# A change to a kernel

A Trainium2 kernel in raw Bass. Each change is traced through the code before it is run; then its result is given, and at the end why.

## The inputs

The reference program's inputs, by name, type and shape:

~~~text
x: float32 [4, 512, 512]
itok_BxS_13_99985: int32 [4, 512]
ctx_2048: float32 [4, 512, 512]
L0_attn_Wq: float32 [512, 512]
L0_attn_Wk: float32 [512, 512]
L0_attn_Wv: float32 [512, 512]
L0_attn_Wo: float32 [512, 512]
L0_ffn_w_gate: float32 [512, 2048]
L0_ffn_w_up: float32 [512, 2048]
L0_ffn_w_down: float32 [2048, 512]
~~~

## The kernel

This version passes the check below. Parts that the changes do not touch are left out, as marked.

~~~python
from contextlib import ExitStack
import concourse.bass as bass
from concourse import mybir
F32 = mybir.dt.float32
F32R = mybir.dt.float32r
BF16 = mybir.dt.bfloat16
F16 = mybir.dt.float16
I32 = mybir.dt.int32
ALU = mybir.AluOpType
ACT = mybir.ActivationFunctionType
AX = mybir.AxisListType
P = 128
HEADS = 16
EPS = 1e-5
NEG = -3.0e38
def wait_apart(eng, passed, waits):
# ... lines 17 to 22 stand in the diff
    for n in range(first, last):
        k, i, j = chain[n]
        ins = pe.matmul(out, a(k, i), b(k, j), start=(n == 0), stop=(n == len(chain) - 1))
    return ins
def attention(nc, w_dram, w_split, stacks, ident, idx_all, x_t, x_raw, s_xraw, x_rows,
              sorted_rows, s_sc, route, context, scratch, B, T, D):
    KT = D // P
    NB = T // P
    HD = D // HEADS
    SLOTS = P // HD
    HPT = P // HD
    NM = D // P
    UPH = NB - 1
    UPM = HPT * UPH
    UPB = NM * UPM
    AHEAD_S, AHEAD_MAX, AHEAD_HI, AHEAD_LO, AHEAD_V = 3, 2, -1, -1, -2
    RP = 4
    scale = 1.0 / float(T) ** 0.5
    wh, wl = w_split
    with ExitStack() as ctx:
        def sb(name, shape, dt):
            return ctx.enter_context(nc.sbuf_tensor(name, shape, dt))
        def sem(name):
# ... lines 46 to 52 stand in the diff
        V0, V1, V2, ONE, VW = HD, 2 * HD, 0, 3 * HD, 3 * HD + 2
# ... lines 54 to 66 stand in the diff
        ones_bf = sb("ones_bf", [P, P], BF16)
        smax = sb("smax", [P, NB, HEADS], F32)
        nmax = sb("nmax", [P, NB, HEADS], F32)
        rsum = sb("rsum", [P, NB, HEADS], F32)
        c_up = sb("c_up", [P, NB, HEADS], F32)
        n_up = sb("n_up", [P, NB, HEADS], F32)
        den = sb("den", [P, NB, HEADS], F32)
        den2 = sb("den2", [P, NB, HEADS], F32)
        rinv = sb("rinv", [P, NB, HEADS], F32)
        z = [sb(f"z{i}", [P, D], F32) for i in range(NB)]
        s_pad = sem("s_pad")
        def quarters(t):
            return t.rearrange("p (k n) -> p k n", k=KT)
        head, rest = slice(0, P), slice(P, D)
        v_raw = [probs[k][:, :] for k in range(KT)]
        wo_raw = [z[k][:, :] for k in range(KT)]
        qk_raw = [quarters(z[0][:, :]), quarters(z[1][:, :]),
                  quarters(o_raw[:, 0:NB - 1, :, :].rearrange("p r h d -> p (r h d)")),
                  quarters(v_tail[:, :, :].rearrange("p r d -> p (r d)"))]
        s_x0 = [sem(f"s_x0{k}") for k in range(KT)]
        s_wqk = [sem(f"s_wqk{i}") for i in range(4)]
        s_wv, s_wo_in = sem("s_wv"), sem("s_wo_in")
        s_wh, s_wl = sem("s_wh"), sem("s_wl")
        s_woh, s_wol = sem("s_woh"), sem("s_wol")
        s_id = sem("s_id")
        s_last = sem("s_last")
        s_issued = sem("s_issued")
        root_of_one = sb("root_of_one", [P, 1], F32)
        issued = sb("issued", [P, 1], F32)
        ln = LayerNorm(nc, ctx, "ln1", D)
        bank = [ctx.enter_context(nc.psum_tensor(f"bank{i}", [P, 512], F32)) for i in range(8)]
        S, TP, OB, PJ = bank[0:3], bank[3:5], bank[5:7], bank[7]
        VB, OT, WB = bank[0:4], bank[5:7], (bank[4], bank[7])
        SF = [(bank[3], bank[5], bank[6])] + [(bank[3],) * 3] * (B - 1)
# ... lines 101 to 171 left out
        ALONE = HEADS - 1
        def sum_parts(eng, side, b, c):
            part = [o_part[c % 2][:, :, i:i + HD] for i in (V0, V1, V2)]
            n = 3 * (b if side else b * ALONE + c)
            eng.wait_ge(s_oe, b * HEADS + c + 1)
# ... lines 177 to 179 left out
            eng.tensor_tensor(o_raw[:, :, c, :], part[0], part[1], ALU.add).then_inc(s_os[side], 1)
        def norm_heads(eng, side, b, m):
# ... lines 182 to 191 left out
            above = c_up[:, 0:NB - 1, hs].unsqueeze(3).broadcast_to([P, NB - 1, HPT, HD])
            link(eng.tensor_tensor(den[:, :, hs], c_up[:, :, hs], n_up[:, :, hs], ALU.mult))
            if side == 1:
                link(eng.tensor_tensor(o_tmp[side][:, :, :, :], tail, above, ALU.mult))
                sum_parts(eng, side, b, HEADS - 1)
# ... lines 197 to 205 left out
            link(eng.tensor_tensor(o_raw[:, 0:NB - 1, hs, :], o_raw[:, 0:NB - 1, hs, :], o_tmp[side][:, :, :, :],
                                   ALU.add))
            ins = eng.tensor_tensor(o_raw[:, :, hs, :], o_raw[:, :, hs, :],
                                    rinv[:, :, hs].unsqueeze(3).broadcast_to([P, NB, HPT, HD]), ALU.mult)
# ... lines 210 to 212 left out
        block = ctx.enter_context(nc.Block())
# ... lines 214 to 219 left out
        def _(pool):
# ... lines 221 to 224 left out
            def v_last(b, j):
                pool.wait_ge(s_v1, b * NB + j + 1)
                pool.tensor_tensor(v3[:, j, :, V2:V2 + HD], v_rest[j % 2][:, :].rearrange("p (h d) -> p h d", d=HD),
                                   v3[:, j, :, V1:V1 + HD], ALU.subtract).then_inc(s_v2, 1)
# ... lines 229 to 244 left out
            pool.affine_select(out=mask[:, T - P:T], in_=mask[:, T - P:T], compare_op=ALU.is_ge, fill=0.0,
# ... lines 246 to 259 left out
            for b in range(B):
# ... lines 261 to 279 left out
                def place(r):
                    wait_apart(pool, ln.s_passed[1],
                               [(s_x1, b * NB + r + 1) if b < LAST or r < NB - 1 else (s_last, 1)])
                    pool.indirect_dma_start(sorted_rows, bass.IndirectOffsetOnAxis(idx_all[:, b * NB + r:b * NB + r + 1], 0),
# ... lines 284 to 295 left out
        def _(sp):
# ... lines 297 to 304 left out
            def stack_in(b, g):
# ... lines 306 to 308 left out
                order = (0, 1, 0, 1) if side == 0 else (0, 0, 1, 1)
                for slot, half in enumerate(order):
                    sp.dma_start(stack[side][m % 2][slot * HD:(slot + 1) * HD, :, :].bitcast(F32),
                                 scratch[side][half].rearrange("(h r) t -> r h t", r=HD)).then_inc(s_st[side], 16)
# ... lines 313 to 358 left out
        def _(pe):
# ... lines 360 to 385 left out
            def transposes(b, u):
# ... lines 387 to 390 left out
                for j in range(places_of(rows)[1] // P):
                    ins = pe.transpose(TP[u % TR][:, j * P:(j + 1) * P], probs[u % RP][:, j * P:(j + 1) * P],
                                       ident[:, :])
                ins.then_inc(s_T, 1)
            def values(b, u):
                m, h, rows = units[u]
                c = m * HPT + h
                if u % UPH == 0 and c >= OR:
                    pe.wait_ge(s_oe, b * HEADS + c - OR + 1)
                pe.wait_ge(s_lo, b * UPB + u + 1)
                for r, place in places_of(rows)[0]:
                    out = OB[c % OR][:, r * VW:(r + 1) * VW]
                    chain = [(j, half, at) for j in range(r + 1) for half, at in ((0, V2), (1, V0))]
                    for n, (j, half, at) in enumerate(chain):
                        p = (pt_hi, pt_lo)[half][u % RP][:, place + j * P:place + (j + 1) * P]
# ... lines 406 to 416 left out
            def v_sum(b, n):
# ... lines 418 to 423 left out
                for part in (V0, V1, V2):
                    ins = pe.matmul(SF[b][n][:, :], ones_bf[:, :], v3[:, NB - 1 - n, :, part:part + HD],
                                    start=(part == V0), stop=(part == V2))
                ins.then_inc(s_sf, 1)
            def turn_heads(b, r):
# ... lines 429 to 433 left out
                for k in range(KT):
                    ins = pe.transpose(OT[r % 2][:, k * P:(k + 1) * P],
                                       o_raw[:, r, k * HPT:(k + 1) * HPT, :].rearrange("p h d -> p (h d)"),
                                       ident[:, :])
                ins.then_inc(s_ot, 1)
            def out_product(b, r):
# ... lines 440 to 444 left out
                matmul3(pe, WB[r % 2][:, :], lambda k, i: ot_hl[i][r % 2][:, k, :],
                        lambda k, i: (wh, wl)[i][3][:, k, :], KT).then_inc(s_wo, 1)
            def turn_group(m):
# ... lines 448 to 455 left out
                for r in range(NB):
                    ins = pe.transpose(turn_bank(m)[:, r * P:(r + 1) * P],
                                       o_raw[:, r, m * HPT:(m + 1) * HPT, :].rearrange("p h d -> p (h d)"),
# ... lines 459 to 525 left out
        def _(act):
# ... lines 527 to 532 left out
            def exps(b, u):
# ... lines 534 to 536 left out
                if u >= RP:
                    act.wait_ge(s_T, b * UPB + u - RP + 1)
                for r, at in places_of(rows)[0]:
                    ins = act.activation(probs[u % RP][:, at:at + cols(r)], S[u % SR][:, at:at + cols(r)], ACT.Exp,
                                         bias=nmax[:, r, c:c + 1])
                ins.then_inc(s_e, 1)
            def hi(b, u):
                n = places_of(units[u][2])[1]
                act.wait_ge(s_T, b * UPB + u + 1)
                if u >= RP:
                    act.wait_ge(s_pv, b * UPB + u - RP + 1)
                act.activation(pt_hi[u % RP][:, 0:n], TP[u % TR][:, 0:n], ACT.Copy).then_inc(s_hi, 1)
# ... lines 549 to 554 left out
            def v_split(b, blocks):
                for j in blocks:
                    act.wait_ge(s_vp, b * NB + j + 1)
                    act.activation(v3[:, j, :, V0:V0 + HD], VB[j][:, :].rearrange("p (h d) -> p h d", d=HD), ACT.Copy).then_inc(s_v0, 1)
                for j in blocks:
                    act.wait_ge(s_vr, b * NB + j + 1)
                    act.activation(v3[:, j, :, V1:V1 + HD], v_rest[j % 2][:, :].rearrange("p (h d) -> p h d", d=HD),
# ... lines 562 to 571 left out
            def turned_hi(b, r):
# ... lines 573 to 575 left out
                act.activation(ot_hl[0][r % 2][:, :, :].rearrange("p k t -> p (k t)"), OT[r % 2][:, :],
# ... lines 577 to 580 left out
            def norm_rows(b, r):
                ln.scale_act(act, z[r][:, :], z[r][:, :], ln.shift[:, r, :], b * NB + r, r, ln.s_sh, b * NB + r + 1,
# ... lines 583 to 587 left out
            def batch(b, more):
                for u in range(UPB - AHEAD_HI):
# ... lines 590 to 596 left out
                    if u + AHEAD_HI >= 0:
                        hi(b, u + AHEAD_HI)
# ... lines 599 to 613 left out
                copy_out(b, HEADS - 1)
# ... lines 615 to 659 left out
        def _(dve):
# ... lines 661 to 668 left out
            def maxima(b, u):
# ... lines 670 to 672 left out
                for r, at in places_of(rows)[0]:
                    dve.tensor_tensor_reduce(out=S[u % SR][:, at:at + cols(r)], in0=S[u % SR][:, at:at + cols(r)],
                                             in1=mask[:, T - cols(r):T], scale=1.0, scalar=NEG, op0=ALU.mult,
                                             op1=ALU.max, accum_out=smax[:, r, c:c + 1]).then_inc(s_mx, 1)
            def negated(b, u):
# ... lines 678 to 680 left out
                dve.wait_ge(s_mx, (b * HEADS + c) * NB + rows_done[u % UPH])
# ... lines 682 to 691 left out
            def lo(b, u):
                n = places_of(units[u][2])[1]
                dve.wait_ge(s_hi, b * UPB + u + 1)
                dve.tensor_tensor(pt_lo[u % RP][:, 0:n], TP[u % TR][:, 0:n], pt_hi[u % RP][:, 0:n],
# ... lines 696 to 700 left out
            def v_split(b, blocks):
                for j in blocks:
                    dve.wait_ge(s_v0, b * NB + j + 1)
                    dve.wait_ge(s_v2, b * NB + max(j - 1, 0))
                    dve.tensor_tensor(v_rest[j % 2][:, :].rearrange("p (h d) -> p h d", d=HD),
                                      VB[j][:, :].rearrange("p (h d) -> p h d", d=HD), v3[:, j, :, V0:V0 + HD],
# ... lines 707 to 715 left out
            def turned_lo(b, r):
# ... lines 717 to 719 left out
                dve.tensor_tensor(ot_hl[1][r % 2][:, :, :].rearrange("p k t -> p (k t)"), OT[r % 2][:, :],
                                  ot_hl[0][r % 2][:, :, :].rearrange("p k t -> p (k t)").bitcast(F32),
# ... lines 722 to 736 left out
            def batch(b, more):
                places = (routing, route.places(dve))[b] if b < 2 else iter(())
                for u in range(0 if b > 0 else -AHEAD_MAX, UPB - AHEAD_LO):
# ... lines 740 to 744 left out
                    if u + AHEAD_LO >= 0:
                        lo(b, u + AHEAD_LO)
# ... lines 747 to 759 left out
                if not more:
# ... lines 761 to 763 left out
                    for r in range(NB):
                        add_x(b, r)
                        if r > 0:
                            ln.turn_round(dve, ln.shift[:, r - 1, :], b * NB + r - 1, r - 1, ln.s_sh)
# ... lines 768 to 780 left out
                            statistics(b, r)
                    elif step == "scores":
                        for u in range(AHEAD_S):
                            maxima(b + 1, u)
                            if u > 0:
                                negated(b + 1, u - 1)
                        negated(b + 1, AHEAD_S - 1)
                    elif step == "sum":
                        v_above(b + 1, r)
            def qk_lo(i):
                cs = (head, rest)[i // 2]
                dve.wait_ge(s_wh, (1, 2, KT + 3, KT + 4)[i])
                dve.tensor_tensor(wl[i % 2][:, :, cs], qk_raw[i], wh[i % 2][:, :, cs].bitcast(F32),
                                  ALU.subtract).then_inc(s_wl, 1)
            qk_lo(0)
            for k in range(KT):
                x_split(0, k)
            qk_lo(1)
            for k in range(KT):
                dve.wait_ge(s_wh, 2 + k + 1)
                dve.tensor_tensor(wl[2][:, k, :], v_raw[k], wh[2][:, k, :].bitcast(F32),
                                  ALU.subtract).then_inc(s_wl, 1)
            split_proj(0, 0)
            qk_lo(2)
            split_proj(0, 1)
            qk_lo(3)
            routing = route.chain(dve, counts[0], counts[1])
            for j in range(NB):
                v_split(0, (j,))
                if j == 0:
                    next(routing)
            next(routing)
            split_proj(0, 2)
            dve.wait_ge(s_const, NCONST)
# ... lines 815 to 821 stand in the diff
        self.mv = sb("mv", [P, ring, 2])
        self.var = sb("var", [P, ring, 1])
        self.r = sb("r", [P, ring, 1])
        self.half = sb("half", [P, 1])
        self.s_half = ctx.enter_context(nc.semaphore(f"{name}_s_half"))
        self.s_passed = [ctx.enter_context(nc.semaphore(f"{name}_s_passed{i}")) for i in range(2)]
        self.s_st = ctx.enter_context(nc.semaphore(f"{name}_s_stats"))
# ... lines 829 to 836 stand in the diff
        pool.memset(self.half[:, :], -0.5).then_inc(self.s_half, 1)
    def statistics(self, dve, z, s_z, z_count, n, i):
        dve.wait_ge(s_z, z_count)
        dve.bn_stats(self.stats[:, i, :], z[:, :]).then_inc(self.s_st, 1)
        wait_apart(dve, self.s_passed[0], [(self.s_st, n + 1)])
        dve.bn_aggr(self.mv[:, i, :], self.stats[:, i, :]).then_inc(self.s_mv, 1)
    def scale(self, dve, z, out, n, i, s_out):
        dve.wait_ge(self.s_r, n + 1)
        dve.tensor_scalar(out[:, :], z[:, :], self.mv[:, i, 0:1], self.r[:, i, :], ALU.subtract,
                          ALU.mult).then_inc(s_out, 1)
    def root(self, act, eps, n, i):
        act.wait_ge(self.s_mv, n + 1)
        act.activation(self.var[:, i, :], self.mv[:, i, 1:2], ACT.Sqrt, bias=eps).then_inc(self.s_ve, 1)
    def turn_round(self, dve, shift, n, i, s_shift):
        dve.wait_ge(self.s_ve, n + 1)
        dve.reciprocal(self.r[:, i, :], self.var[:, i, :]).then_inc(self.s_r, 1)
        if shift is None:
            return
        dve.wait_ge(self.s_r, n + 1)
        dve.scalar_tensor_tensor(out=shift, in0=self.mv[:, i, 0:1], scalar=-1.0, in1=self.r[:, i, :],
                                 op0=ALU.mult, op1=ALU.mult).then_inc(s_shift, 1)
    def scale_act(self, act, z, out, shift, n, i, s_shift, shift_count, s_out):
        act.wait_ge(s_shift, shift_count)
        act.activation(out, z, ACT.Identity, scale=self.r[:, i, :], bias=shift).then_inc(s_out, 1)
    def rstd(self, pool, n, i, shifted=True):
        wait_apart(pool, self.s_passed[1], [(self.s_mv, n + 1)])
        pool.tensor_scalar(self.var[:, i, :], self.mv[:, i, 1:2], EPS, None, ALU.add).then_inc(self.s_ve, 1)
        if shifted:
            pool.tensor_scalar(self.minus[:, i, :], self.mv[:, i, 0:1], -1.0, None, ALU.mult).then_inc(self.s_nm, 1)
        pool.wait_ge(self.s_ve, n + 1)
        pool.tensor_tensor(self.r[:, i, :], self.var[:, i, :], self.half[:, :], ALU.pow).then_inc(self.s_r, 1)
        if shifted:
            pool.wait_ge(self.s_nm, n + 1)
            pool.wait_ge(self.s_r, n + 1)
            pool.tensor_tensor(self.shift[:, i, :], self.minus[:, i, :], self.r[:, i, :],
                               ALU.mult).then_inc(self.s_sh, 1)
class Route:
    def __init__(self, nc, ctx, tok_src, idx_all, tile_expert, slot_idx, place_idx, N, E, VOCAB):
        NT = N // P
        NS = NT + E - 1
        self.NT, self.NS, self.E, self.per_expert = NT, NS, E, VOCAB // E
        self.N, self.tok_src, self.idx_all, self.tile_expert = N, tok_src, idx_all, tile_expert
        self.slot_idx, self.place_idx = slot_idx, place_idx
        def sb(name, shape, dt=F32):
            return ctx.enter_context(nc.sbuf_tensor(name, shape, dt))
        self.tok = sb("tok_sb", [P, NT], I32)
# ... lines 883 to 886 left out
        self.before = sb("before", [P, P], BF16)
# ... lines 888 to 890 left out
        self.n_pad = sb("n_pad", [P, E], I32)
        self.n_tiles = sb("n_tiles", [P, E], I32)
        self.n_rows = sb("n_rows", [P, E], I32)
# ... lines 894 to 898 left out
        self.tile_i = sb("tile_i", [P, NS], I32)
        self.tile_f = sb("tile_f", [P, NS])
        self.past = sb("past", [P, E - 1, NS])
        self.expert_f = sb("expert_f", [P, NS])
        self.slot_i = sb("slot_i", [P, NS], I32)
        self.slot_f = sb("slot_f", [P, NS])
        self.shift = sb("shift", [P, NS])
        self.end = sb("end", [P, NS])
        self.valid = sb("valid", [P, NS])
# ... lines 908 to 912 left out
        self.s_place = ctx.enter_context(nc.semaphore("s_place"))
        self.s_tok, self.s_c, self.s_v, self.s_m = [ctx.enter_context(nc.semaphore(n))
# ... lines 915 to 918 left out
        self.PADS = NS - NT
        self.PAD_DONE = 2 + E + 2 * (E - 1) + 2
        self.pad_idx = sb("pad_idx", [P, self.PADS], I32)
        self.pad_at = sb("pad_at", [P, self.PADS])
        self.pad_over = sb("pad_over", [P, E - 1, self.PADS])
        self.s_idx_all = ctx.enter_context(nc.semaphore("s_idx_all"))
    def load(self, sp):
        sp.dma_start(self.tok[:, :], self.tok_src).then_inc(self.s_tok, 16)
    def start(self, pool):
        pool.memset(self.before[:, :], 1.0).then_inc(self.s_c, 1)
        pool.iota(self.tile_i[:, :], [[P, self.NS]], base=0, channel_multiplier=0).then_inc(self.s_c, 1)
        pool.iota(self.slot_i[:, :], [[P, self.NS]], base=0, channel_multiplier=1).then_inc(self.s_c, 1)
# ... lines 931 to 939 left out
    def chain(self, dve, inside, tiles):
        E, NT = self.E, self.NT
# ... lines 942 to 973 left out
        shift, i = 1, 0
        while shift < NT:
            did(ready().tensor_tensor(run[1 - i][:, :, NT:], run[i][:, :, NT:],
                                      run[i][:, :, NT - shift:2 * NT - shift], ALU.add))
            shift, i = 2 * shift, 1 - i
# ... lines 979 to 1013 left out
        did(ready().tensor_copy(self.tile_expert[:, :], self.expert_f[:, :]))
        yield
        ready().tensor_copy(self.idx_all[:, :], self.pos[:, :]).then_inc(self.s_idx_all, 1)
    def places(self, dve):
        E, NT, NS, per, base, past = self.E, self.NT, self.NS, self.per, self.base, self.past
        first, gap, stop, shift, end, at, at2 = (self.first, self.gap, self.stop, self.shift, self.end, self.at,
# ... lines 1020 to 1056 left out
        for acc, by, start in ((shift, self.gap_step, gap), (end, self.stop_step, stop)):
# ... lines 1058 to 1062 left out
                yield
        did(ready().tensor_tensor(self.valid[:, :], self.slot_f[:, :], end[:, :], ALU.is_lt))
        yield
        did(ready().scalar_tensor_tensor(out=end[:, :], in0=shift[:, :], scalar=float(self.N), in1=self.valid[:, :],
                                         op0=ALU.add, op1=ALU.mult))
        yield
        did(ready().scalar_tensor_tensor(out=shift[:, :], in0=self.slot_f[:, :], scalar=float(self.N), in1=end[:, :],
                                         op0=ALU.add, op1=ALU.subtract))
        yield
        did(ready().tensor_copy(self.slot_idx[:, :], shift[:, :]))
        yield
        did(ready().tensor_tensor(at[:, :, :], at2[:, :, :], gap[:, :].unsqueeze(2).broadcast_to([P, E, NT]),
                                  ALU.subtract))
        yield
        did(ready().tensor_tensor(at2[:, :, :], at[:, :, :], self.onehot[:, :, :], ALU.mult))
        yield
        did(ready().tensor_reduce(self.pos[:, :], at2[:, :, :].rearrange("p e t -> p t e"), AX.X, ALU.add))
        yield
        did(ready().tensor_copy(self.place_idx[:, :], self.pos[:, :]))
class ContextHalves:
    def __init__(self, nc, ctx, src, raw, hi, lo):
        self.src, self.raw, self.hi, self.lo = src, raw, hi, lo
        self.s_in = [ctx.enter_context(nc.semaphore(f"s_ctx{e}")) for e in range(len(raw))]
        self.s_hi = ctx.enter_context(nc.semaphore("s_mh"))
        self.s_lo = ctx.enter_context(nc.semaphore("s_ml"))
    def load(self, sp, e):
        sp.dma_start(self.raw[e], self.src[e]).then_inc(self.s_in[e], 16)
    def cut_hi(self, act, e):
        act.wait_ge(self.s_in[e], 16)
        act.activation(self.hi[:, e], self.raw[e], ACT.Copy).then_inc(self.s_hi, 1)
    def cut_lo(self, dve, e):
        dve.wait_ge(self.s_hi, e + 1)
        dve.tensor_tensor(self.lo[:, e], self.raw[e], self.hi[:, e].bitcast(F32), ALU.subtract).then_inc(self.s_lo, 1)
class FfnWeights:
# ... lines 1097 to 1102 stand in the diff
        self.s_raw = [ctx.enter_context(nc.semaphore(f"s_fraw{i}")) for i in range(self.RING)]
        self.s_hi = ctx.enter_context(nc.semaphore("s_ph"))
        self.s_lo = ctx.enter_context(nc.semaphore("s_pl"))
    def place(self, i, half):
        return self.gate_up[i % 2][half][:, i // 2, :, :].rearrange("p k n -> p (k n)")
    def load(self, sp, n, i, src):
        if not isinstance(n, int) or n >= self.RING:
            sp.wait_ge(self.s_lo, n - self.RING + 1)
        sp.dma_start(self.raw[i % self.RING][:, :], src).then_inc(self.s_raw[i % self.RING], 16)
    def cut_hi(self, act, n, i, dst):
        act.wait_ge(self.s_raw[i % self.RING], (n - i % self.RING) * (16 // self.RING) + 16)
        act.activation(dst, self.raw[i % self.RING][:, :], ACT.Copy).then_inc(self.s_hi, 1)
    def cut_lo(self, dve, n, i, dst, hi):
        dve.wait_ge(self.s_hi, n + 1)
        dve.tensor_tensor(dst, self.raw[i % self.RING][:, :], hi.bitcast(F32), ALU.subtract).then_inc(self.s_lo, 1)
def late(nc, big, x2, context, ident, tile_expert, slot_idx, place_idx, sorted_rows, s_sc, ordered_rows, order_dram, weights,
         gate, up, down, out_rows, N, E, D, I):
    KT = D // P
    NS = N // P + E - 1
    RING = weights.RING
    RR = 4
    J = 4
    TW = 512
    RW = TW // P
    CH = J * P
    NCH = I // CH
    NR = N // TW
    NT = N // P
    GUP, DP = 2 * J, J
    PIECES = GUP + DP
    LINKS = 11
    EARLY = NS - 8
    TURN = NS - RW
    m_hl = [context.hi, context.lo]
    src = sorted_rows.rearrange("(t p) d -> t p d", p=P)
    blocks = ordered_rows[0:N, :].rearrange("(r i p) d -> r p i d", p=P, i=RW)
    xt = [b[:, 0:KT * N].rearrange("p (k n) -> p k n", k=KT) for b in big]
    with ExitStack() as ctx:
        def sb(name, shape, dt=F32, at=ctx):
# ... lines 1142 to 1151 stand in the diff
        shift = sb("ln3_shift", [P, 2 * RW])
        hs = [sb(f"hs_{x}", [P, J, TW], F32R) for x in ("hi", "lo")]
# ... lines 1154 to 1159 stand in the diff
            z = [sb(f"ez{i}", [P, D], F32, ectx) for i in range(2)]
            y = [sb(f"y{i}", [P, D], F32, ectx) for i in range(2)]
            sg = [sb(f"sg{i}", [P, D], F32, ectx) for i in range(2)]
            gu = [sb(f"gu{i}", [P, D], F32, ectx) for i in range(2)]
        wd = [sb(f"wd_{h}", [P, J, D], F32R) for h in ("hi", "lo")]
        mag = sb("mag", [P, J, TW])
        h = [h0, sb("h1", [P, J, TW])]
        wins = sb("wins", [P, J, TW], BF16)
        beats = sb("beats", [P, 6, TW], BF16)
        wg, wu = weights.gate_up
        bank = [ctx.enter_context(nc.psum_tensor(f"f_bank{i}", [P, 512], F32)) for i in range(8)]
        XB, EU, EG, EY = bank[0:2], bank[2:4], bank[4:6], bank[6:8]
        GB, UB, YB = bank[0:2], bank[2:4], bank[4:8]
        s_ml = context.s_lo
        s_rows = [sem(f"s_rows{i}") for i in range(RR)]
        s_eT, s_eh, s_el = sem("s_eT"), sem("s_eTh"), sem("s_eTl")
        s_eu, s_esg, s_gu = sem("s_eu"), sem("s_esg"), sem("s_gu")
        s_gT, s_gh, s_gl = sem("s_gT"), sem("s_gTh"), sem("s_gTl")
        s_ey, s_ez, s_ye = sem("s_ey"), sem("s_ez"), sem("s_ye")
        s_yd = [sem(f"s_yd{i}") for i in range(2)]
        s_pl = weights.s_lo
        s_g, s_u, s_sg, s_h = sem("s_fg"), sem("s_fu"), sem("s_fsg"), sem("s_fh")
        s_mag, s_ch, s_hh, s_hl = sem("s_mag"), sem("s_ch"), sem("s_hh"), sem("s_hl")
        s_y, s_acc = sem("s_fy"), sem("s_facc")
        s_x3, s_out = sem("s_x3"), sem("s_fout")
        s_in = [sem(f"s_x2in{r}") for r in range(NR)]
        s_xT, s_xTh, s_xTl = sem("s_x2T"), sem("s_x2Th"), sem("s_x2Tl")
        s_moved = sem("s_moved")
        s_eps, s_shift = sem("s_eps"), sem("s_shift")
        s_mean, s_sq, s_rs = sem("s_mean"), sem("s_sq"), sem("s_rs")
        s_tok, s_order, s_order_in = sem("s_token"), sem("s_order"), sem("s_order_in")
        s_passed = sem("s_late_passed")
        block = ctx.enter_context(nc.Block())
        def later(n, first):
            return not isinstance(n, int) or n >= first
        def tiles(eng, step):
# ... lines 1196 to 1200 left out
            for n in range(EARLY, NS):
                step(n, n % 4, 1 if n < NS - 1 else 2)
# ... lines 1203 to 1208 left out
        def landed(n):
            return [(s_yd[0], (n // 2 + 1) * 16), (s_yd[1], (n + 1) // 2 * 16)]
# ... lines 1211 to 1222 left out
        def _(sp):
# ... lines 1224 to 1227 left out
            def block_in(r):
                for s, value in landed(r * RW + RW - 1 + E - 1):
                    sp.wait_ge(s, value)
                sp.dma_start(x2[:, r * RW:(r + 1) * RW, :], blocks[r]).then_inc(s_in[r], 16)
            def step(n, q, where):
                if later(n, 0) and (not isinstance(n, int) or n + 3 < NS):
                    load(n + 3, (q + 3) % 4)
                if isinstance(n, int):
# ... lines 1236 to 1241 left out
                    if n == NS - 3:
# ... lines 1243 to 1256 left out
            sp.wait_ge(s_ey, NS)
# ... lines 1258 to 1263 left out
        def _(pool):
            def place(n):
                wait_apart(pool, s_passed, [(s_ye, n + 1)])
                pool.indirect_dma_start(ordered_rows, bass.IndirectOffsetOnAxis(slot_idx[:, n:n + 1], 0),
                                        y[n % 2][:, :], None).then_inc(s_yd[n % 2], 16)
            def write(t):
                wait_apart(pool, s_passed, [(s_x3, t + 1)])
                pool.indirect_dma_start(out_rows, bass.IndirectOffsetOnAxis(order[:, t:t + 1], 0),
                                        x2[:, t, :], None).then_inc(s_out, 16)
            pool.wait_ge(s_sc, NT * 16)
            ln2.start(pool)
            ln3.start(pool)
            pool.memset(eps[:, :], EPS).then_inc(s_eps, 1)
            pool.iota(token[:, :], [[P, NT]], base=0, channel_multiplier=1).then_inc(s_tok, 1)
            for n in range(NS):
                ln2.rstd(pool, n, n % 4, False)
                place(n)
            wait_apart(pool, s_passed, [(s_tok, 1), (s_acc, 2 * RW)])
            for t in range(NT):
                pool.indirect_dma_start(order_dram, bass.IndirectOffsetOnAxis(place_idx[:, t:t + 1], 0),
                                        token[:, t:t + 1], None).then_inc(s_order, 16)
            wait_apart(pool, s_passed, [(s_order, NT * 16)])
            pool.dma_start(order[:, :], order_dram.rearrange("(t p) a -> p (t a)", p=P),
                           allow_slow_non_contiguous=True).then_inc(s_order_in, 16)
            wait_apart(pool, s_passed, [(s_order_in, 16)])
            for r in range(NR - 2):
                for t in range(r * RW, (r + 1) * RW):
                    ln3.rstd(pool, t, t % 8, False)
                for t in range(r * RW, (r + 1) * RW):
                    write(t)
            def rstd_of_squares(n):
                i = (NT - 2 * RW + n) % 8
                wait_apart(pool, s_passed, [(s_sq, n + 1)])
                pool.tensor_scalar(spread[:, n, :], squares[:, n, :], 1.0 / D, EPS, ALU.mult, ALU.add).then_inc(s_rs, 1)
                pool.wait_ge(s_rs, 3 * n + 1)
                pool.tensor_tensor(ln3.r[:, i, :], spread[:, n, :], ln3.half[:, :], ALU.pow).then_inc(s_rs, 1)
                pool.wait_ge(s_rs, 3 * n + 2)
                pool.tensor_tensor(shift[:, n:n + 1], minus_mean[:, n, :], ln3.r[:, i, :], ALU.mult).then_inc(s_rs, 1)
# ... lines 1302 to 1309 left out
        def _(pe):
# ... lines 1311 to 1326 left out
            def expert_of(n):
                return pe.value_load(tile_expert[0:1, bass.ds(n, 1)], min_val=0, max_val=E - 1)
# ... lines 1329 to 1369 left out
            def turn(t):
                pe.wait_ge(s_in[t // RW], 16)
                if RW <= t < 2 * RW:
                    pe.wait_ge(s_ez, NS)
# ... lines 1374 to 1378 left out
            def inner(c, v):
# ... lines 1380 to 1383 left out
                if first and v < 2:
                    pe.wait_ge(s_gu, NS - 1 + (v == 0))
# ... lines 1386 to 1407 left out
            def body(c, first, ends):
                for v in range(NR * J):
                    inner(c, v)
                    if first:
                        if v == 0:
                            last(expert_of(NS - 1), NS - 1, (NS - 1) % 2)
# ... lines 1414 to 1425 left out
        def _(act):
# ... lines 1427 to 1463 left out
            def magnitudes(c, r, half=None):
# ... lines 1465 to 1469 left out
                else:
                    act.wait_ge(s_ez, NS)
# ... lines 1472 to 1481 left out
            def normed(t):
                n = t - (NT - 2 * RW)
                ready = (s_rs, 3 * (n + 1)) if n < RW else (s_shift, n - RW + 1)
                ln3.scale_act(act, x2[:, t, :], x2[:, t, :], shift[:, n:n + 1], t, t % 8, *ready, s_x3)
# ... lines 1486 to 1489 left out
            def body(c, first, last):
                for v in range(NR * J):
# ... lines 1492 to 1501 left out
                    if v == J - 1:
                        if first:
                            act.wait_ge(s_ey, NS)
# ... lines 1505 to 1532 left out
            for t in range(NT - RW, NT):
                ln3.root(act, eps[:, :], t - RW, t % 8)
# ... lines 1535 to 1538 left out
        def _(dve):
            def lo(dst_hl, banks, i, s_in, s_out, n):
# ... lines 1541 to 1544 left out
            def add(n, q):
# ... lines 1546 to 1549 left out
                ln2.statistics(dve, z[q % 2], s_ez, n + 1, n, q)
            def norm(n, q):
                if later(n, 2):
                    dve.wait_ge(s_yd[q % 2], (n - q % 2) * 8)
                ln2.scale(dve, z[q % 2], y[q % 2], n, q, s_ye)
            def step(n, q, where):
# ... lines 1556 to 1560 left out
                if where < 2 and later(n, 1):
                    lo(ext, XB, 1 - i, s_eh, s_el, n + 1)
                if isinstance(n, int) and n >= TURN:
                    turned_lo(n - TURN)
                if where > 0:
                    add(n - 1, (q + 3) % 4)
                lo(gt, EG, i, s_gh, s_gl, n)
                if where > 0:
                    norm(n - 1, (q + 3) % 4)
                if isinstance(n, int) and EARLY < n <= EARLY + RING:
                    p = n - EARLY - 1
                    weights.cut_lo(dve, p, p, weights.place(p, 1), weights.place(p, 0))
            def gate_up_piece(c, i):
                weights.cut_lo(dve, PIECES * (c + 1) + i, i, weights.place(i, 1), weights.place(i, 0))
            def turned_lo(t):
                dve.wait_ge(s_xTh, t + 1)
                dve.tensor_tensor(turned(t)[1], turn_bank(t)[:, :].rearrange("p (k t) -> p k t", k=KT),
                                  turned(t)[0].bitcast(F32), ALU.subtract).then_inc(s_xTl, 1)
            def product(c, v):
                r, j = v // J, v % J
                n = c * NR * J + v
                dve.wait_ge(s_u, n + 1)
                dve.wait_ge(s_sg, n + 1)
                rr = c * NR + r
                if j == 0 and later(rr, 2):
                    dve.wait_ge(s_hh, rr - 1)
                elif j == 0 and rr == 1:
                    for s, value in landed(NS - 1):
                        dve.wait_ge(s, value)
                dve.tensor_tensor(h[r % 2][:, j, :], UB[v % 2][:, :], fsg[v % 2][:, :], ALU.mult).then_inc(s_h, 1)
            def pair(x, i, j, tw):
                return x[:, i:j + 1:j - i, tw]
            def compare(c, r, half=None):
                n, tw = c * NR + r + (half or 0), tokens(half)
                dve.wait_ge(s_mag, n + 1)
                if isinstance(n, int) and n == 0:
                    dve.wait_ge(s_gT, NS)
                for i, at in ((0, 0), (1, 3), (2, 5)):
                    w = J - 1 - i
                    dve.tensor_tensor(beats[:, at:at + w, tw],
                                      mag[:, i:i + 1, tw].broadcast_to([P, w, tw.stop - tw.start]),
                                      mag[:, i + 1:J, tw], ALU.is_ge).then_inc(s_ch, 1)
                dve.wait_ge(s_ch, LINKS * n + 3)
            def choose(c, r, half=None):
                n, tw = c * NR + r + (half or 0), tokens(half)
                hr = h[r % 2]
                b01, b02, b03, b12, b13, b23 = range(6)
                dve.tensor_tensor(pair(wins, 0, 3, tw), pair(beats, b01, b03, tw), pair(beats, b02, b13, tw),
                                  ALU.add).then_inc(s_ch, 1)
                dve.tensor_tensor(wins[:, 1, tw], beats[:, b12, tw], beats[:, b13, tw], ALU.add).then_inc(s_ch, 1)
                dve.tensor_tensor(wins[:, 2, tw], beats[:, b02, tw], beats[:, b12, tw], ALU.add).then_inc(s_ch, 1)
                dve.wait_ge(s_ch, LINKS * n + 6)
                dve.tensor_tensor(pair(wins, 0, 3, tw), pair(wins, 0, 3, tw), pair(beats, b03, b23, tw),
                                  ALU.add).then_inc(s_ch, 1)
                dve.tensor_tensor(wins[:, 1, tw], wins[:, 1, tw], beats[:, b01, tw], ALU.subtract)
                dve.tensor_tensor(wins[:, 2, tw], wins[:, 2, tw], beats[:, b23, tw], ALU.subtract).then_inc(s_ch, 1)
                dve.wait_ge(s_ch, LINKS * n + 8)
                for j, (op, least) in enumerate(((ALU.is_ge, 1.5), (ALU.is_ge, 0.5), (ALU.is_le, 0.5),
                                                 (ALU.is_le, 1.5))):
                    ins = dve.scalar_tensor_tensor(out=hr[:, j, tw], in0=wins[:, j, tw], scalar=least,
                                                   in1=hr[:, j, tw], op0=op, op1=ALU.mult)
                    if j > 0:
                        ins.then_inc(s_ch, 1)
            def kept_lo(c, r, half=None):
                n, tw = c * NR + r, tokens(half)
                dve.wait_ge(s_hh, n + 1 + (half or 0))
                if later(n, 1):
                    dve.wait_ge(s_y, RW * n - (RW // 2 if half == 0 else 0))
                dve.tensor_tensor(hs[1][:, :, tw], h[r % 2][:, :, tw], hs[0][:, :, tw].bitcast(F32),
                                  ALU.subtract).then_inc(s_hl, 1)
            def rounded(t):
                n = t - (NT - 2 * RW)
                ln3.turn_round(dve, shift[:, n:n + 1], t - RW, t % 8, s_shift)
            def add_with_sum(c, r, ts):
# ... lines 1635 to 1641 left out
                dve.tensor_scalar(minus_mean[:, ts[0]:ts[-1] + 1, :], sums[:, ts[0]:ts[-1] + 1, :], -1.0 / D, None,
# ... lines 1643 to 1651 left out
            def statistics(c, r, t):
                ln3.statistics(dve, x2[:, r * RW + t, :], s_acc, RW * (c * NR + r) + t + 1, r * RW + t, (r * RW + t) % 8)
            def norm_rows(r):
                for t in range(RW):
                    rows = x2[:, r * RW + t, :]
                    ln3.scale(dve, rows, rows, r * RW + t, (r * RW + t) % 8, s_x3)
            def body(c, first, last):
                for v in range(NR * J):
                    product(c, v)
                    if first:
                        if v == 0:
                            add(NS - 1, (NS - 1) % 4)
                            norm(NS - 1, (NS - 1) % 4)
# ... lines 1665 to 1687 left out
            lo(ext, XB, 0, s_eh, s_el, 0)
            context.cut_lo(dve, 3)
            lo(ext, XB, 1, s_eh, s_el, 1)
# ... lines 1691 to 1694 left out
            last = (NCH - 1, NR - 1)
            done = (NCH - 1, NR - 2)
            compare(*last, 0)
            choose(*last, 0)
            add_with_sum(*done, (0, 1))
            kept_lo(*last, 0)
            compare(*last, 1)
            choose(*last, 1)
            add_with_sum(*done, (2, 3))
            kept_lo(*last, 1)
            for t in range(RW):
                at = NT - RW + t
                add_up(*last, False, (t,))
                ln3.statistics(dve, x2[:, at, :], s_acc, RW * ((NCH - 1) * NR + NR - 1) + t + 1, at - RW, at % 8)
                if t > 0:
                    rounded(at - 1)
            rounded(NT - 1)
def build(nc, x, x_t, tok, ctx_t, wq, wk, wv, wo, gate, up, down, out):
    B, T, D = x.shape
    N = B * T
    E = ctx_t.shape[0]
    I = down.shape[0]
    VOCAB = 25000
    KT = D // P
    NB = T // P
    NS = N // P + E - 1
    def scratch(name, shape):
        return nc.dram_tensor(name, shape, F32, kind="Internal").ap()
    qk_dram = [[scratch(f"{n}_{h}_dram", [P, T]) for h in ("hi", "lo")] for n in "qk"]
    sorted_rows = scratch("sorted_dram", [NS * P, D])
    ordered_rows = scratch("ordered_dram", [N + NS * P, D])
    order_dram = nc.dram_tensor("order_dram", [N, 1], I32, kind="Internal").ap()
    with ExitStack() as ctx:
        def sb(name, shape, dt):
# ... lines 1729 to 1745 stand in the diff
        x2 = rows_kept[:, :, :]
        with ExitStack() as actx:
            x_raw = actx.enter_context(nc.sbuf_tensor("x_raw", [P, KT * T], F32))
            w_vo = big[0][:, 0:4 * KT * D].rearrange("p (i k n) -> p i k n", i=4, k=KT)
            w_split = [[w_qk[:, i], w_qk[:, 2 + i], w_vo[:, i], w_vo[:, 2 + i]] for i in range(2)]
            x_t = x_t.rearrange("b (k p) t -> b p k t", p=P)
            w_dram = [w.rearrange("(k p) n -> p k n", p=P) for w in (wq, wk, wv, wo)]
            attention(nc, w_dram, w_split, big[1], ident, idx_all, x_t, x_raw, s_xraw,
                      x.rearrange("b (r p) d -> b p r d", p=P), sorted_rows, s_sc,
                      Route(nc, actx, tok, idx_all, tile_expert, slot_idx, place_idx, N, E, VOCAB), context, qk_dram, B, T, D)
        weights = FfnWeights(nc, ctx, D, 4)
        late(nc, big, x2, context, ident, tile_expert, slot_idx, place_idx, sorted_rows, s_sc, ordered_rows, order_dram,
             weights, gate, up, down.rearrange("(c p j) n -> c p j n", p=P, j=4), out.rearrange("b t d -> (b t) d"),
             N, E, D, I)
def kernel(x, itok_BxS_13_99985, ctx_2048, L0_attn_Wq, L0_attn_Wk, L0_attn_Wv, L0_attn_Wo, L0_ffn_w_gate,
           L0_ffn_w_up, L0_ffn_w_down):
    import numpy as np
    from concourse import bacc
    from concourse.bass_utils import run_bass_kernel_spmd
    def by_group(w):
        d, i = w.shape
        w = w.reshape(d // P, P, i // 512, P, 4)
        return np.ascontiguousarray(w.transpose(2, 4, 1, 0, 3)).reshape(i // 512, 4, P, d)
    x = np.asarray(x)
    arrays = {
        "x": x,
        "x_t": np.ascontiguousarray(x.transpose(0, 2, 1)),
        "tok": np.ascontiguousarray(np.asarray(itok_BxS_13_99985).reshape(-1, P).T),
        "ctx_t": np.ascontiguousarray(np.asarray(ctx_2048).transpose(0, 2, 1)),
        "wq": np.asarray(L0_attn_Wq),
        "wk": np.asarray(L0_attn_Wk),
        "wv": np.asarray(L0_attn_Wv),
        "wo": np.asarray(L0_attn_Wo),
# ... lines 1779 to 1789 left out
~~~

## The check

Each version is built for the chip and then run in the instruction-level simulator with its race detector on. The run must end, and the outputs must be finite and agree with the reference within bounds. A version can fail by a data race, a semaphore race, a deadlock, NaN or inf, wrong values, a read of memory that it has not written, or a refusal by the build. The simulator fills memory that was never written with NaN and refuses most reads of bytes that still belong to an earlier tile.

## Change 1, to the kernel above

~~~diff
--- before.py
+++ after.py
@@ -17,6 +17,11 @@
     for sem, value in waits:
         eng.wait_ge(sem, value)
     eng.sem_inc(passed, 1)
+HOME = 128
+def go_home(nc, ctx, name):
+    short = (HOME - (nc.sbuf_base + 31) // 32 * 32) % 512
+    if short:
+        ctx.enter_context(nc.sbuf_tensor(name, [P, short // 4], F32))
 def matmul3(pe, out, a, b, steps, first=0, last=None):
     chain = [(k, i, j) for k in range(steps) for i, j in ((0, 0), (0, 1), (1, 0))]
     last = len(chain) if last is None else last
@@ -46,7 +51,11 @@
             return ctx.enter_context(nc.semaphore(name))
         x_turned = x_raw[:, :].rearrange("p (k t) -> p k t", k=KT)
         x_res = x_raw[:, :].rearrange("p (r d) -> p r d", r=NB)
+        go_home(nc, ctx, "in_front_of_x")
         x_hl = [sb("x_hi", [P, KT, T], F32R), sb("x_lo", [P, KT, T], F32R)]
+        probs = [sb(f"probs{i}", [P, T], F32) for i in range(RP)]
+        o_raw = sb("o_raw", [P, NB, HEADS, HD], F32)
+        ot_hl = [[sb(f"ot_{h}{i}", [P, KT, P], F32R) for i in range(2)] for h in ("hi", "lo")]
         qk_hl = [[sb(f"{n}_{h}", [P, T], F32R) for h in ("hi", "lo")] for n in "qk"]
         stack_all = stacks[:, 0:4 * HPT * T].rearrange("p (s i h t) -> p s i h t", s=2, i=2, h=HPT)
         stack = [[stack_all[:, side, i] for i in range(2)] for side in range(2)]
@@ -54,13 +63,10 @@
         v3 = sb("v3", [P, NB, HEADS, VW], BF16)
         v_rest = [sb(f"v_rest{i}", [P, D], F32) for i in range(2)]
         v_tail = sb("v_tail", [P, NB - 1, D], F32)
-        probs = [sb(f"probs{i}", [P, T], F32) for i in range(RP)]
         pt_hi = [sb(f"pt_hi{i}", [P, T], F16) for i in range(RP)]
         pt_lo = [sb(f"pt_lo{i}", [P, T], F16) for i in range(RP)]
-        o_raw = sb("o_raw", [P, NB, HEADS, HD], F32)
         o_part = [sb(f"o_part{i}", [P, NB, VW], F32) for i in range(2)]
         o_tmp = [sb(f"o_tmp{i}", [P, NB - 1, HPT, HD], F32) for i in range(2)]
-        ot_hl = [[sb(f"ot_{h}{i}", [P, KT, P], F32R) for i in range(2)] for h in ("hi", "lo")]
         mask = sb("mask", [P, T], F32)
         minus_one = sb("minus_one", [P, 1], F32)
         eps = sb("ln1_eps", [P, 1], F32)
@@ -815,7 +821,7 @@
             for b in range(B):
                 batch(b, b < B - 1)
 class LayerNorm:
-    def __init__(self, nc, ctx, name, D, ring=4):
+    def __init__(self, nc, ctx, name, D, ring=4, shifted=True):
         self.D = D
         sb = lambda n, shape: ctx.enter_context(nc.sbuf_tensor(f"{name}_{n}", shape, F32))
         self.stats = sb("stats", [P, ring, 6])
@@ -829,8 +835,9 @@
         self.s_mv = ctx.enter_context(nc.semaphore(f"{name}_s_mv"))
         self.s_ve = ctx.enter_context(nc.semaphore(f"{name}_s_ve"))
         self.s_r = ctx.enter_context(nc.semaphore(f"{name}_s_r"))
-        self.minus = sb("minus", [P, ring, 1])
-        self.shift = sb("moved", [P, ring, 1])
+        if shifted:
+            self.minus = sb("minus", [P, ring, 1])
+            self.shift = sb("moved", [P, ring, 1])
         self.s_nm = ctx.enter_context(nc.semaphore(f"{name}_s_minus"))
         self.s_sh = ctx.enter_context(nc.semaphore(f"{name}_s_sh"))
     def start(self, pool):
@@ -1097,6 +1104,7 @@
     RING = 4
     def __init__(self, nc, ctx, D, J):
         KT = D // P
+        go_home(nc, ctx, "in_front_of_weights")
         self.raw = [ctx.enter_context(nc.sbuf_tensor(f"fw_raw{i}", [P, D], F32)) for i in range(self.RING)]
         self.gate_up = [[ctx.enter_context(nc.sbuf_tensor(f"{n}_{h}", [P, J, KT, P], F32R)) for h in ("hi", "lo")]
                         for n in ("wg", "wu")]
@@ -1142,10 +1150,10 @@
             return at.enter_context(nc.sbuf_tensor(name, shape, dt))
         def sem(name):
             return ctx.enter_context(nc.semaphore(name))
-        ln2 = LayerNorm(nc, ctx, "ln2", D)
-        ln3 = LayerNorm(nc, ctx, "ln3", D, 8)
+        ln2 = LayerNorm(nc, ctx, "ln2", D, shifted=False)
+        ln3 = LayerNorm(nc, ctx, "ln3", D, 8, shifted=False)
         token = sb("token", [P, NT], I32)
-        order = sb("order", [P, NT], I32)
+        order = token
         eps = sb("eps", [P, 1])
         root_of_eps = sb("root_of_eps", [P, 1])
         sums, minus_mean, squares, spread = [sb(f"ln3_{x}", [P, RW, 1]) for x in ("sums", "minus_mean", "squares", "spread")]
@@ -1154,6 +1162,7 @@
         fsg = [sb(f"fsg{i}", [P, TW]) for i in range(2)]
         h0 = sb("h0", [P, J, TW])
         with ExitStack() as ectx:
+            go_home(nc, ectx, "in_front_of_ext")
             ext = [[sb(f"xt_{h}{i}", [P, KT, P], F32R, ectx) for i in range(2)] for h in ("hi", "lo")]
             gt = [[sb(f"gt_{h}{i}", [P, KT, P], F32R, ectx) for i in range(2)] for h in ("hi", "lo")]
             rows = [sb(f"rows{i}", [P, D], F32, ectx) for i in range(RR)]
@@ -1729,17 +1738,18 @@
             return ctx.enter_context(nc.sbuf_tensor(name, shape, dt))
         def sem(name):
             return ctx.enter_context(nc.semaphore(name))
+        go_home(nc, ctx, "in_front_of_ident")
         ident = sb("ident", [P, P], F32)
-        idx_all = sb("idx_all", [P, N // P], I32)
-        tile_expert = sb("tile_expert", [P, NS], I32)
-        slot_idx = sb("slot_idx", [P, NS], I32)
-        place_idx = sb("place_idx", [P, N // P], I32)
         s_xraw = sem("s_xraw")
         s_sc = sem("s_sc")
         big = [sb(f"big_{h}", [P, max(E * KT * D, KT * N)], F32R) for h in ("hi", "lo")]
         with nc.sbuf_tensor("w_qk", [P, 4, KT, D], F32R) as w_qk_tile:
             w_qk = w_qk_tile[:, :, :, :]
         rows_kept = sb("rows_kept", [P, N // P, D], F32)
+        idx_all = sb("idx_all", [P, N // P], I32)
+        tile_expert = sb("tile_expert", [P, NS], I32)
+        slot_idx = sb("slot_idx", [P, NS], I32)
+        place_idx = sb("place_idx", [P, N // P], I32)
         hi_lo = [b[:, 0:E * KT * D].rearrange("p (e k n) -> p e k n", e=E, k=KT) for b in (big[1], big[0])]
         context = ContextHalves(nc, ctx, ctx_t.rearrange("e (k p) n -> e p k n", p=P),
                                 [rows_kept[:, e * KT:(e + 1) * KT, :] for e in range(E)], *hi_lo)
~~~

### Trace

1. The diff, hunk by hunk.
- `go_home` is new. It allocates an F32 filler `[P, short // 4]`, where `short` brings the rounded `nc.sbuf_base` to 128 modulo 512.
- In attention, a filler goes in front of `x_hi`. `probs`, `o_raw` and `ot_hl` move up behind `x_hl`, with unchanged shapes.
- `LayerNorm` takes `shifted=True`, and `minus` and `shift` exist only if it is set.
- `FfnWeights` gets a filler in front of `fw_raw`.
- In late, ln2 and ln3 become `shifted=False`, `order = token` replaces a buffer, and a filler goes in front of `ext`.
- In build, a filler goes in front of `ident`. `idx_all`, `tile_expert`, `slot_idx` and `place_idx` move behind `rows_kept`.
- No wait, increment, PSUM bank or engine instruction changes.

2. Is the filler legal? The base is rounded to 32 and HOME is 128, so `short` is a multiple of 32 from 0 to 480. Zero is skipped by `if short:`. The smallest shape is [128, 8]. The four names differ, and `P` is a module global. `HOME` stands before the def. Each filler enters the same ExitStack as the tensors behind it (`ctx` or `ectx`), so release stays last-in first-out. Nobody reads or writes a filler, so no NaN comes from one. `nc.sbuf_base` is used nowhere else in the printed lines; the Trainium skill does not say what it holds, and the forecast takes it as the current top of the allocation.

3. Are the moved attention names defined before use? `RP` = 4 and `HD` stand above. `v_raw = [probs[k][:, :] ...]` and `qk_raw`, which uses `o_raw`, come later. The uses of `probs`, `o_raw` and `ot_hl` keep their sizes: 4 x 2048, 8192 and 4 x 2048 bytes. Their aliases are views of the tensors, not addresses, so the sharing among `probs`, `z`, `o_raw` and `v_tail` is the same before and after. No two live tensors come to overlap.

4. The index buffers used to stand in front of `big` and now follow `rows_kept`. The suspicion is `w_qk`. It is allocated under `with nc.sbuf_tensor("w_qk", ...)` and released at once, while `w_qk` the view lives on through attention. `rows_kept` takes its place, and whatever follows `rows_kept` is hit if `w_qk` is longer.
 Sizes: the quarter view with `rest = slice(P, D)` needs KT*(D-P) = (NB-1)*D, which holds with KT = NB = 4 and D = T = 512. `w_qk` is 4*4*512*4 = 32768 bytes. `rows_kept` is N/P * 2048 bytes. `context.cut_lo(dve, 3)` means E is at least 4, and `rows_kept[:, e * KT:(e + 1) * KT, :]` for e = 3 reaches row 16, so N/P is at least 16 and `rows_kept` is at least 32768 bytes. With N = 2048 the two end on the same byte, and `idx_all` starts just past it. The route's write of `idx_all` therefore does not touch wq or wk. That closes the overlap with equality and no margin.

5. Can an index buffer be overwritten later? They are in build's `ctx`, below `x_raw` and below the weights, so neither attention's nor late's stack reaches them. `place_idx` is read by late's pool DMAs and `tile_expert` by `pe.value_load`; both keep their own bytes.

6. `shifted=False`. Who reads `self.minus` or `self.shift` of ln2 and ln3? `ln2.rstd(pool, n, n % 4, False)` and `ln3.rstd(pool, t, t % 8, False)` skip both `if shifted:` blocks. `scale` reads mv and r. `turn_round` and `scale_act` are passed late's own `shift[:, n:n + 1]`. `rstd_of_squares` writes `ln3.r` and that same `shift`. `start` is only a memset of `half`. ln1 keeps the default, and attention's `ln.shift[:, r, :]` stands. The left-out lines of late could hold another use, but none is seen.

7. `order = token`, both [P, NT] I32. The sequence on pool is:
- `pool.iota(token[:, :], ...).then_inc(s_tok, 1)`, then a wait on `(s_tok, 1)`.
- For each t from 0 to 15: a scatter that reads `token[:, t:t + 1]` and increments `s_order` by 16.
- `wait_apart(pool, s_passed, [(s_order, NT * 16)])` waits for 256. Only these sixteen printed DMAs increment it, so 256 means that every one has completed, its source read included.
- `pool.dma_start(order[:, :], ...)` then overwrites `token`, and `(s_order_in, 16)` is waited for before any `write(t)`.
 The skill's page on DMA says that the full increment means the data has landed. The WAR pair is closed by the wait for 256, the WAW pair against the iota by `(s_tok, 1)`, and the RAW pair by `(s_order_in, 16)`. No printed line reads token values after the reload.

8. Space in late is close, so it is added in bytes with 32-byte padding, starting from a base of 0.
- Filler 128, ident 512: 640.
- `big` 65536: 66176. `rows_kept` 32768: 98944.
- Index buffers with NS = 19: 64 + 96 + 96 + 64 = 320: 99264, which is 448 modulo 512.
- Filler 192: 99456. `fw_raw` 8192 and gate_up 32768: 140416.
- ln2: 96 + 32*4 = 224. ln3: 192 + 64 + 32*3 = 352. `token` 64, `eps` and `root_of_eps` 64, four statistics 128, `shift` 32: 141280.
- `hs` 16384, `fsg` 4096, `h0` 8192: 169952.
- ectx: filler 160 and 20 tiles of 2048 = 40960: 211072, then released.
- After it: `wd` 16384, `mag` 8192, `h1` 8192, `wins` 4096, `beats` 6144, so 43008: 212960.
 The SBUF page gives about 208 KiB, 212992 bytes. The total just fits. Without the 192 bytes saved on minus, moved and order it would not.

9. Is that sum sensitive to the base? Any base up to 128 ends at the same 212960, since the first filler absorbs it. The old version ended at 212832 plus the base, so the base is at most 160 under this limit; only a base between 129 and 160 would break the new one.

10. Space in attention. Growth is at most the fillers at `ident` and `x_hi`, under 1 KiB. The printed tensors reach about 206 KB, and several Route and small tensors are left out, so the total cannot be formed. This stays a residual risk.

11. Late's buffers now lie over other attention bytes than before. The transfers of attention for which late itself waits are the scatters counted by `s_sc`, which read attention's rows. Pool waits `s_sc` for NT*16 before its first memset. The first row loads of sp stand in left-out lines, but they read `sorted_rows`, and the `fw_raw` loads lie in the same queue. The shift of `z` is at most a few hundred bytes, and `z` remains near the end of attention's stack, so the same kind of late buffer covers it.

12. Weighing. No order of instructions changed, and each aliasing is closed. The riskiest new access is the reload into `token`, closed by `[(s_order, NT * 16)]`. Next is the placement of `idx_all` behind the equally long `w_qk`. What remains is a refusal for space, either by the narrow margin in late or by the unseen sum in attention. The forecast is a pass.

Verdict before the run: it passes the check (chance of passing: 85 in 100).

### Result

The version failed with a data race.

~~~text
RaceCondition: Single-core race (core 0)
WRITE(wins) without proper synchronization with prior op READ(y1) that updates s_yd1 to 144, but this WRITE only waited on s_yd1 >= 128. The prior op is SDMA packets on SWDGE queue 0 (qPoolDynamic) engines 0,1,2,3,4,5,6,7,8,9,10,11,12,13,14,15 (#36 on engine 0).
Prior Instruction I-9523 :  PL DMACopy out=[dt.float32@ordered_dram_set:[[512, 4480], [1, 512]]] in=[dt.float32@y1_set:[[512, 128], [1, 512]], dt.int32@slot_idx_set+17:[[19, 128], [1, 1]], R[Pool_last_index_9521]] queue=qPoolDynamic mode=Copy oob_is_err=True cce_op=AluOpType.bypass single_packet=False ant_dge_precooked=False  update:S[s_yd1]+=16
Current Instruction I-14736 : DVE TensorTensor wait:S[s_ch]>=3 out=[dt.bfloat16@wins_set:[[2048, 128], [1536, 2], [1, 512]]] in=[dt.bfloat16@beats_set:[[3072, 128], [1024, 2], [1, 512]], dt.bfloat16@beats_set+512:[[3072, 128], [1536, 2], [1, 512]]] op=AluOpType.add  update:S[s_ch]++1
~~~

## Trying a fix

DVE I-14736, in `choose`, writes `wins` after waiting for only `s_yd1 >= 128`. Pool I-9523, `place(17)`, still reads `y1`; its completion brings `s_yd1` to 144. The filler `go_home(nc, ectx, "in_front_of_ext")` set this off: it moves the `ectx` tiles by 160 bytes and is released with them, so `wd` starts without it. With the trace's base, `y1` now spans 200832 to 202880, and `wins` starts at 202720. Before, both met at 202592. The `landed(NS - 1)` wait guards only `h1`, at `rr == 1`. `wins` needs it before the first `choose`. Keeping the filler in `ctx` would instead end at 213120, above 212992. The other shifted edges, `mag` over `gt` and `beats` over `sg`, likely stay covered by `s_ez` and `s_gT`.

~~~diff
--- before.py
+++ after.py
@@ -1605,4 +1605,6 @@
                 if isinstance(n, int) and n == 0:
                     dve.wait_ge(s_gT, NS)
+                    for s, value in landed(NS - 1):
+                        dve.wait_ge(s, value)
                 for i, at in ((0, 0), (1, 3), (2, 5)):
                     w = J - 1 - i
~~~

`landed(NS - 1)` asks for 160 on `s_yd0` and 144 on `s_yd1`, the final counts, so every read of `y` ends before `wins` is written. `norm(NS - 1, ...)` follows `product` at `v == 0`, while the first comparison needs all four slices; `place(18)` therefore depends on nothing behind the new wait, and no deadlock is expected. Space is unchanged. The remaining risk is another shifted edge hidden by this race, in left-out lines. Chance of passing: 85 in 100.

The patched version passed the check.

The run confirms that ordering the scatters before the first `choose` ends the race; the patched version was not run on a chip. It cures the fault and keeps every line of the change. It orders a little more than needed: `wins` lies over `y1` alone of the two `y` tiles, so 144 on `s_yd1` suffices there, and 160 on `s_yd0` is extra. The try names only two of the other shifted edges: `wd_lo` now also lies over the last 160 bytes of `ext`, and `h1` over the last 160 bytes of `rows`; the run that passed reported no fault there. The remarks on `mag`, `beats` and the place of the first comparison rest partly on left-out lines.

## Why change 1 failed

Deciding rule, from the code and the message: two tensors may share bytes only if their conflicting accesses are ordered; here, between the scatter's read and the write by DVE, a wait for the scatter's full count gives that order. Before the change, placement protected these lines: `wins` lay over `sg`, so `compare` needed no wait for the scatters. A chip could be harmed: the DMA page makes the full semaphore count the proof of completion, and up to 40 floats per row of tile 17 could be wrong (not run).

The trace in hindsight. Step 8 computed "filler 160 and 20 tiles of 2048 = 40960: 211072, then released" and then laid out `wd`, `mag`, `h1`, `wins` and `beats`, but only for the space total. It never compared the two sets of offsets. Both were in hand: counted from the filler's start, `y1` ends at 160 + 32768 and `wins` begins at 32768.

Step 2 is right that release stays last-in first-out, but it did not ask what the release of the filler does: `wd` and the tensors behind it start without the 160 bytes, and so shift against the `ectx` tiles. Step 11 said "the same kind of late buffer covers it", looked only at attention's bytes, and left the reuse inside late unvisited. Step 12 then claimed that "each aliasing is closed" and that only a refusal for space remained.

The printed waits showed the gap: `product` waits for `landed(NS - 1)` at `rr == 1`, and `compare` had no such wait.

The sums in step 8 hold on recount, and NS = 19 agrees with the message. The sizes in step 4 fit it too: 4480 = 2048 + 19 * 128 rows.

To carry over. When padding or any other change of size or order shifts tensors whose bytes are reused after release, list the offsets of the tensors before and after release. For each new overlapping pair, find what orders the last conflicting access to the earlier tensor before the later one is accessed, asynchronous DMA reads included.
